# A change to a kernel

A Trainium2 kernel in raw Bass. Each change is traced through the code before it is run; then its result is given, and at the end why.

## The inputs

From the reference program:

~~~python
kernel_name = 'mk_gnn_preln_d2_gnn_r8_4a36c8'
~~~

The reference program's inputs, by name, type and shape:

~~~text
x: float32 [6250, 128]
src: int32 [100000]
dst: int32 [100000]
edge_type_16: int32 [100000]
L0_gnn_basis1: float32 [8, 128, 128]
L0_gnn_w_comp1: float32 [16, 8]
L0_gnn_loop_w1: float32 [128, 128]
L0_gnn_bias1: float32 [128]
L0_gnn_basis2: float32 [8, 128, 128]
L0_gnn_w_comp2: float32 [16, 8]
L0_gnn_loop_w2: float32 [128, 128]
L0_gnn_bias2: float32 [128]
L1_gnn_W1: float32 [128, 128]
L1_gnn_a1_src: float32 [4, 32]
L1_gnn_a1_dst: float32 [4, 32]
L1_gnn_b1: float32 [128]
L1_gnn_g1: float32 [128]
L1_gnn_beta1: float32 [128]
L1_gnn_W2: float32 [128, 128]
L1_gnn_a2_src: float32 [4, 32]
L1_gnn_a2_dst: float32 [4, 32]
L1_gnn_b2: float32 [128]
L1_gnn_g2: float32 [128]
L1_gnn_beta2: float32 [128]
~~~

## The kernel

This version passes the check below. Parts that the changes do not touch are left out, as marked.

~~~python
import concourse.bass as bass
from concourse import mybir
from contextlib import ExitStack
N = 6250
E = 100000
D = 128
NR = 16
NBAS = 8
P = 128
NW = 49
NPAD = NW * P
LASTROWS = N - (NW - 1) * P
RF = 112
TPR = 7
RL = TPR * P
NT = RF * TPR
NS = 832
NG = -(-E // P)
NGS = NG + NW - 1
# ... lines 20 to 28 stand in the diff
EVERY = 9
NK = (NS - 1 - FIRST) // EVERY + 1
# ... lines 31 to 33 left out
NSG = 16
BIG = 1.0e30
# ... lines 36 to 38 left out
HW = NW // 2
SLOW_STORES = (24, 30)
# ... lines 41 to 46 stand in the diff
NB = len(CLOSE) + 1
LASTK = CLOSE[-1][2]
WEIGHTS = {b + 1 + i: (j, i) for j, (b, _, _) in enumerate(CLOSE) for i in range(14)}
# ... lines 50 to 57 left out
NPAIR = (NW + 1) // 2
# ... lines 59 to 62 left out
def counted(text, first=1):
    return {name: first + i for i, name in enumerate(text.split())}
CONST = counted("ones zero ident iota identb hm0 hm1 hm2 hm3 hm negs ios tri sli")
# ... lines 66 to 76 stand in the diff
               " dcs pf pb als dx ff ll cl fe ep ee sc")
PREP = counted("tran0 tran1 tran2 ald0 tran3 ald1 tran4 ald2 tran5 ald3 tran6 ald4 tran7 ald5 ald6 ald7 dcr ft cc mt far")
A3V = counted("a0 r0 a1 r1 a2 LL AC0 AC1 AC2 AC3 AC4 AC5 AC6 AC7")
# ... lines 80 to 83 left out
    def __init__(self, sem, names, base=0):
        self.sem, self.names, self.base, self.n = sem, names, base, base
    def at(self, name, turn=0):
        return self.base + turn * len(self.names) + self.names[name]
# ... lines 88 to 91 left out
def build(nc, I, out, dbg=None):
    f32 = mybir.dt.float32
    i32 = mybir.dt.int32
# ... lines 95 to 99 left out
    with ctx:
        def sb(name, shape, dt=f32):
            return ctx.enter_context(nc.sbuf_tensor(name, shape, dt))
        def sem(name):
            return ctx.enter_context(nc.semaphore(name))
        Tt = [nc.dram_tensor(f"Ttab{l}", [NR * NROW, D], f32).ap() for l in range(2)]
        T2 = [nc.dram_tensor(f"Gtab{l}", [NROW, 132], f32).ap() for l in range(2)]
        X1D = nc.dram_tensor("X1D", [NROW, D], f32).ap()
# ... lines 108 to 116 stand in the diff
        IL = sb("IL", [P, NS])
        OFF = sb("OFF", [1, NS], i32)
# ... lines 119 to 127 stand in the diff
        negs = sb("negs", [1, 4])
        H = sb("H", [P, 4, P])
        lw = [sb(f"lw{l}", [P, P]) for l in range(2)]
        rb = [sb(f"rb{l}", [P, P]) for l in range(2)]
        wx = [sb(f"wx{l}", [P, CW]) for l in range(2)]
        wt = sb("wt", [P, 2, P])
        ab = sb("ab", [P, 2, 8])
        gcol = sb("gcol", [P, 2, 3])
# ... lines 136 to 142 stand in the diff
        rstd = sb("rstd", [P, NW])
# ... lines 144 to 150 stand in the diff
        LL = sb("LL", [1, 132])
        FF = sb("FF", [1, 132])
        PF = sb("PF", [1, 132])
        PB = sb("PB", [1, 132])
        ST = sb("ST", [1, 132])
        SB = sb("SB", [1, 132])
        left = sb("left", [1, 1], i32)
        CC = sb("CC", [1, 2, P])
# ... lines 159 to 165 stand in the diff
        mix_par = [sem(f"mix_params{l}") for l in range(2)]
        first_params, params = sem("first_params"), sem("params")
# ... lines 168 to 172 left out
        stats, scaled, stat_root = sem("layer_stats"), sem("layer_scale"), sem("layer_root")
        flagv, flagp = Steps(sem("flag_vector"), FLAGV), sem("flag_sum")
        ranked, sorted_ = sem("ranked"), sem("sorted")
        s_const, s_ready, s_row, s_rank, s_sc, s_back = (sem(f"sort_{n}") for n in ("const", "ready", "row", "rank", "scatter", "back"))
        tv, ta = Steps(sem("tables_vector"), TABV), Steps(sem("tables_scalar"), TABA)
        tp, tg = Steps(sem("tables_tensor"), TABP), Steps(sem("tables_gpsimd"), TABG)
        hn_made, hn_turned, hT_made = sem("hn_made"), sem("hn_turned"), sem("hT_made")
        row_mm, row_a, row_v, row_self = sem("row_products"), sem("row_evicted_scalar"), sem("row_evicted_vector"), sem("row_self")
# ... lines 181 to 187 stand in the diff
        out_norm = sem("out_norm")
        px, xw_made = sem("out_products"), sem("out_evicted")
# ... lines 190 to 192 left out
        rest_done = sem("rest_done")
        late = sem("late_cleared")
# ... lines 195 to 197 left out
        gat_mm, gat_add, gat_scale = sem("gat_products"), sem("gat_added"), sem("gat_scaled")
        endv, end_exp = Steps(sem("end_vector"), ENDV), sem("end_exp")
        o_sum, tail_clear = sem("end_weighed"), sem("tail_cleared")
        o_turned, ot_made, bst_made = sem("end_turned"), sem("end_transposed"), sem("bn_stats")
        bnv, bn_root = Steps(sem("bn_vector"), BNV), sem("bn_root")
        elu_parts, elu_made = sem("elu_parts"), sem("elu_made")
        pr_mm, pr_a, pr_v, t2_sem = sem("project_products"), sem("project_scalar"), sem("project_vector"), sem("t2")
        x3_sem = [sem(f"x3_{g}") for g in range(4)]
        y_turned, y_made, out_sem = sem("out_turned"), sem("out_summed"), sem("out")
        OFT, TIX = TIL[0:1, :], TIL[64:65, :].bitcast(mybir.dt.uint16)[:, 0:NS]
        XW, AC = XA[:, 0:52 * CW], XA[:, 52 * CW:2 * 52 * CW]
        xa2 = XA[:, :].rearrange("p (x c) -> p x c", x=2)
        hn, hT = H[:, 0:2, :], H[:, 2:4, :]
        acw = AC[:, :].rearrange("p (w c) -> p w c", c=CW)
        xww = XW[:, :].rearrange("p (w c) -> p w c", c=CW)
# ... lines 213 to 220 stand in the diff
        share = st6[:, :, :].rearrange("p w k -> p (w k)")[:, 0:NW * 4].rearrange("p (w h) -> p w h", h=4)
        wgt = GID[:, 0:2 * 52 * 4].bitcast(f32).rearrange("p (a e) -> p a e", a=2)
# ... lines 223 to 226 left out
        fsi, fdi, fri, fni = [x.bitcast(i32) for x in flat[0:4]]
        dF, sF, gF, lF, tF = flat[4:9]
        small = Gr[0:RF, 9 * RL:9 * RL + 64]
        iosS = Gr[:, 9 * RL + 64:9 * RL + 64 + NS]
# ... lines 231 to 248 stand in the diff
        RSTA, RSTD = (CC[0:1, k, 0:NW].bitcast(i32) for k in range(2))
        ODX, RSTX = SB[0:1, 0:NKP].bitcast(i32), CC[0:1, 0, NW:2 * NW].bitcast(i32)
# ... lines 251 to 264 left out
        TB = [Sr[:, (j + 1) * 2048:(j + 2) * 2048] for j in range(3)]
        X0 = Sr[:, SRR * P:SRR * P + NW * P]
        x3 = X0.rearrange("p (w f) -> p w f", f=P)
# ... lines 268 to 274 stand in the diff
        REST = E - (RF - 1) * RL
        MIX_BANK = (0, 2, 3, 4)
# ... lines 277 to 282 left out
        def v3(t):
            return t.rearrange("p (h s) -> p h s", h=4)
# ... lines 285 to 297 left out
        def registers(e, name, n):
            return [e.alloc_register(f"{name}_{j}") for j in range(n)]
        def off(e, reg, top):
            return e.snap(reg, min_val=0, max_val=top)
        TBV = []
        for u in range(NW + NTURN):
            TBV.append((TBV[u - 3] if u >= 3 else 0) + (32 if u in SLOW_STORES else 16))
        def wait_store(e, u):
# ... lines 306 to 311 stand in the diff
            return [make(k) for k in range(k0, k0 + TAIL)]
        def finish(x):
            for _ in x:
                pass
        def rank(e):
            flagged = e.alloc_register("unsorted")
            e.reg_load(flagged, flag[0:1, 0:1])
            with e.If_ne(flagged, 0):
# ... lines 320 to 324 left out
                def one_row(r):
                    e.sem_inc(s_ready, 1)
# ... lines 327 to 350 left out
                e.sem_inc(s_rank, 1)
            e.nop().then_inc(ranked, 1)
        def rows(e):
            flagged = e.alloc_register("unsorted")
            e.reg_load(flagged, flag[0:1, 0:1])
            with e.If_ne(flagged, 0):
                with e.Fori(0, RF - 1) as r:
                    e.wait_ge(s_ready, 1)
                    e.sem_clear(s_ready)
                    e.dma_start(f_db.bitcast(i32), i_dst[bass.ds(r * RL, RL)].partition_broadcast(RF)).then_inc(s_row, 16)
                e.wait_ge(s_ready, 1)
                e.sem_clear(s_ready)
                e.dma_start(f_db[:, 0:REST].bitcast(i32), i_dst[(RF - 1) * RL:E].partition_broadcast(RF)).then_inc(s_row, 16)
        def reorder(e):
            flagged = e.alloc_register("unsorted")
            e.reg_load(flagged, flag[0:1, 0:1])
            with e.If_ne(flagged, 0):
# ... lines 368 to 374 left out
                e.sem_inc(s_const, 1)
                e.wait_ge(s_rank, 1)
                with e.Fori(0, RL) as j:
# ... lines 378 to 380 left out
                    for k in range(3):
                        e.indirect_dma_start(out=SRT[k][0:RF * RL, :], out_offset=bass.IndirectOffsetOnAxis(ap=f_one[:, 0:1], axis=0),
                                             in_=f_one[:, 1 + k:2 + k], in_offset=None).then_inc(s_sc, 16)
# ... lines 384 to 516 left out
        def turn_parts(e, k, to):
            rows, sums = (parts_of(k)[:, x, :] for x in range(2))
# ... lines 519 to 532 left out
        def tables_vector(e):
            def then(ins, name):
                tv.done(ins, name)
            def after(name):
                e.wait_ge(tv.sem, tv.at(name))
            e.wait_ge(sorted_, 1)
            then(e.tensor_copy(dF, fdi), "dF")
            then(e.tensor_copy(sF, fsi), "sF")
# ... lines 541 to 556 left out
            e.wait_ge(tp.sem, tp.at("rp"))
# ... lines 558 to 570 left out
            for b in range(TPR):
                if b:
                    after(f"pm{b - 1}")
                then(e.tensor_scalar(out=selt, in0=iosS[0:RF, :], scalar1=cs[:, b:b + 1], scalar2=None, op0=ALU.is_ge), f"sel{b}")
                after(f"sel{b}")
# ... lines 576 to 591 stand in the diff
            yield
            e.wait_ge(const, CONST["sli"])
            then(e.tensor_scalar(out=slh, in0=sli, scalar1=6, scalar2=6, op0=ALU.arith_shift_right, op1=ALU.arith_shift_left), "slh")
            after("slh")
            then(e.tensor_copy(slk[:, 0:TPR], slh), "slk")
            then(e.tensor_scalar(out=sli, in0=sli, scalar1=TG - 1, scalar2=None, op0=ALU.bitwise_and), "sli")
            after("sli")
            then(e.tensor_copy(slb[:, 0:TPR], sli), "slb")
            then(e.tensor_scalar(out=wbi, in0=wb, scalar1=1024.0, scalar2=None, op0=ALU.add), "wbi")
            after("wbi")
            then(e.tensor_scalar(out=wbi, in0=wbi, scalar1=7, scalar2=7, op0=ALU.arith_shift_right, op1=ALU.arith_shift_left), "wbs")
            after("wbs")
            then(e.tensor_copy(wb2[:, 0:7], wbi), "wb2")
            then(e.tensor_scalar(out=wbf, in0=wb, scalar1=1024.0, scalar2=None, op0=ALU.add), "wbf")
            after("wbf")
            then(e.tensor_tensor(wb2[:, 7:14], wbf, wb2[:, 0:7], ALU.subtract), "wb2l")
# ... lines 608 to 610 left out
            for h in range(2):
# ... lines 612 to 615 left out
                e.wait_ge(ta.sem, ta.at(f"dst{h}"))
# ... lines 617 to 619 left out
            for h in range(2):
                e.wait_ge(ta.sem, ta.at(f"oft{h}"))
# ... lines 622 to 657 left out
            then(e.tensor_copy(RSTW, PWK[:, 0:NW]), "rstw")
            then(e.tensor_scalar(out=RSTA, in0=PWK[:, 0:NW], scalar1=float(CW), scalar2=None, op0=ALU.mult), "rsta")
# ... lines 660 to 665 stand in the diff
            then(e.memset(CONT[:, :], -BIG), "cont0")
            e.wait_ge(ta.sem, ta.at("kl1"))
            then(e.tensor_tensor(PFR[:, :], PBR[:, :], DST[0:1, :], ALU.not_equal), "pfr")
            after("cont0")
            then(e.tensor_tensor(CONT[:, 1:NS], PBR[:, 0:NS - 1], DST[0:1, 1:NS], ALU.not_equal), "cont1")
# ... lines 671 to 679 stand in the diff
                    then(e.tensor_scalar(out=ab[:, l, 4 * k:4 * k + 4], in0=hm[:, :], scalar1=acol[:, l, k:k + 1], scalar2=None, op0=ALU.mult), f"{n}{l}")
                yield
        def onward_vector(e, k, wregs):
            u = NW + k
            if k % 8 == 0:
                e.wait_ge(tv.sem, tv.at("rstd"))
# ... lines 686 to 699 left out
        def outward_vector(e, k, wregs, xregs):
# ... lines 701 to 710 left out
            e.scalar_tensor_tensor(
                out=XT[k % 3], in0=AC[:, bass.ds(off(e, wregs[k % 8], 50 * CW), P)], scalar=0.0,
                in1=X0[:, bass.ds(off(e, xregs[k % 8], (NW - 1) * P), P)], op0=ALU.max, op1=ALU.add).then_inc(x1_made, 1)
            yield
            e.wait_ge(x1_made, k + 1)
            e.bn_stats(st6[:, j, :], XT[k % 3]).then_inc(out_norm, 1)
            e.wait_ge(out_norm, 2 * k + 1)
            e.bn_aggr(mv[:, j, :], st6[:, j, :]).then_inc(out_norm, 1)
            e.wait_ge(out_norm, 2 * k + 2)
            e.tensor_scalar(out=rstd[:, j:j + 1], in0=mv[:, j, 1:2], scalar1=EPS, scalar2=None, op0=ALU.add).then_inc(out_var, 1)
# ... lines 721 to 733 left out
        def vector(e):
# ... lines 735 to 738 left out
            e.memset(acw[:, NW - 1, 0:D], 0.0).then_inc(ready, 1)
            for t, v in ((fsi, 0), (fri, 0)):
                e.memset(t, v).then_inc(ready, 1)
            e.wait_ge(const, CONST["ident"])
            mixv.done(e.tensor_reduce(out=mkb, in_=ident[:, :].rearrange("p (b h) -> p b h", b=NBAS), axis=AX, op=ALU.add), "mkb")
            mixv.done(e.tensor_reduce(out=mkh, in_=ident[:, :].rearrange("p (b h) -> p h b", b=NBAS), axis=AX, op=ALU.add), "mkh")
            e.wait_ge(mixv.sem, mixv.at("mkh"))
            for l in range(2):
                w3 = (hn[:, 0, :], pen[:, 0:P])[l].rearrange("p (r b) -> p r b", b=NBAS)
                e.wait_ge(mix_par[l], 32)
                mixv.done(e.tensor_tensor(w3, wc[:, l, :].rearrange("p (r b) -> p r b", b=NBAS),
                                          mkb.unsqueeze(1).to_broadcast([P, NR, NBAS]), ALU.mult), f"w{l}")
                e.wait_ge(mixv.sem, mixv.at(f"w{l}"))
                mixv.done(e.tensor_reduce(out=wcb[l], in_=w3, axis=AX, op=ALU.add), f"c{l}")
                e.wait_ge(mixv.sem, mixv.at(f"c{l}"))
                mixv.done(e.tensor_tensor(wdg[l].rearrange("p (r h) -> p r h", h=16), wcb[l].unsqueeze(2).to_broadcast([P, NR, 16]),
                                          mkh.unsqueeze(1).to_broadcast([P, NR, 16]), ALU.mult), f"wdg{l}")
# ... lines 756 to 764 stand in the diff
                e.tensor_scalar(out=rstd[:, sl], in0=mv[:, sl, 1], scalar1=EPS, scalar2=None, op0=ALU.add).then_inc(scaled, 1)
            def scale(g):
# ... lines 767 to 770 left out
                e.scalar_tensor_tensor(out=nb[:, sl], in0=mv[:, sl, 0], scalar=-1.0, in1=rstd[:, sl], op0=ALU.mult, op1=ALU.mult).then_inc(scaled, 1)
# ... lines 772 to 776 left out
            flagv.done(e.tensor_copy(dF, fdi), "dF")
# ... lines 778 to 788 left out
            for w in range(-1, NW):
# ... lines 790 to 793 left out
                for k in (1, 3):
# ... lines 795 to 797 left out
                    e.tensor_copy(TB[w % 3][:, k * 512:(k + 1) * 512], B[k][:, :]).then_inc(row_v, 1)
# ... lines 799 to 801 left out
                e.tensor_tensor(acw[:, w, 0:D], B[4][:, 0:P], rb[0][:, :], ALU.add).then_inc(row_v, 1)
# ... lines 803 to 810 left out
            for L in range(2):
                if L == 0:
                    e.wait_ge(params, PARAMS)
                    e.wait_ge(tv.sem, tv.at("rstd"))
                    e.wait_ge(row_v, 3 * NW)
                    e.wait_ge(tg.sem, tg.at("of31"))
                    e.wait_ge(ta.sem, ta.at("oft1"))
# ... lines 818 to 878 left out
                e.nop().then_inc(rest_done, 1)
            e.memset(pen[:, :], -BIG).then_inc(late, 1)
            e.memset(FF[:, :], -BIG).then_inc(late, 1)
# ... lines 882 to 887 stand in the diff
            T = L * NC
            adv = xww[:, 0:NW, 132:136]
# ... lines 890 to 896 stand in the diff
            av(e.tensor_copy(a3w[:, 0:NW, 0, :], adv), "a0")
# ... lines 898 to 906 left out
            e.wait_ge(tv.sem, tv.at("rows"))
            e.wait_ge(ta.sem, ta.at("wx1"))
            def prep(c):
                t = T + c
                c0 = c * CH
                def then(ins, name):
                    pv.done(ins, name, t)
                def after(name, back=0):
# ... lines 915 to 921 stand in the diff
                    if k < 8:
                        for s in range(c0 + 4 * k, c0 + 4 * k + 4):
# ... lines 924 to 933 left out
                e.wait_ge(pa.sem, pa.at("dx", t))
# ... lines 935 to 991 left out
                then(e.tensor_tensor(zz[:, 0, :], zz[:, 0, :], zz[:, 1, :], ALU.subtract), "sb")
# ... lines 993 to 1138 left out
            e.bn_stats(acw[:, NW - 1, P:P + 6], acw[:, NW - 1, 0:LASTROWS]).then_inc(bst_made, 1)
# ... lines 1140 to 1154 left out
            for k in range(1, len(CK) + 2):
# ... lines 1156 to 1164 left out
                if L == 0:
                    for q in range(a // 2, (b + 1) // 2):
                        if q not in PAIRS_A:
                            w0, w1 = 2 * q, min(2 * q + 2, NW)
                            e.wait_ge(pr_mm, q + 1)
                            e.tensor_copy(XW[:, w0 * CW:w1 * CW], B[q % 8][:, 0:(w1 - w0) * CW]).then_inc(pr_v, 1)
# ... lines 1171 to 1175 left out
        def tables_scalar(e):
            def then(ins, name):
                ta.done(ins, name)
            def half(name, dst, h, width=P):
                e.wait_ge(tp.sem, tp.at(f"{name}{h}"))
                then(e.copy(dst[:, hsl[h]], B[7][0:width, 0:HS]), f"{name}{h}")
            for _ in range(17):
                yield
            for k, (b0, b1) in enumerate(((0, 4), (4, TPR))):
                e.wait_ge(tp.sem, tp.at(f"gid{k}"))
# ... lines 1186 to 1194 left out
            for h in range(2):
                e.wait_ge(tp.sem, tp.at(f"oft{h}"))
                then(e.copy(TIL[0:64, hsl[h]], B[7][0:64, 0:HS]), f"oft{h}")
# ... lines 1198 to 1207 stand in the diff
            yield
            half("il", IL, 1)
            yield
            e.wait_ge(tv.sem, tv.at("rstd"))
# ... lines 1212 to 1220 left out
        def onward_scalar(e, k, aregs, dregs):
            u = NW + k
            if k % 8 == 0:
                e.wait_ge(tv.sem, tv.at("rstd"))
# ... lines 1225 to 1229 left out
            e.activation(hn[:, u % 2, :], AC[:, bass.ds(off(e, aregs[k % 8], 50 * CW), P)], ACT.Relu).then_inc(hn_made, 1)
            yield
            yield
            for i in range(5):
                if i < 4:
# ... lines 1235 to 1237 left out
                    e.copy(TB[u % 3][:, i * 512:(i + 1) * 512], B[3 + (5 * k + i) % 2][:, :]).then_inc(row_a, 1)
                else:
                    e.wait_ge(row_a, 2 * NW + 4 * k + 4)
                    wait_store(e, u - 1)
                    e.dma_start(rows_of(1, bass.ds(off(e, dregs[k % 8], NPAD), P)), TB[u % 3]).then_inc(tb_sem[u % 3], 16)
                yield
        def outward_scalar(e, k, aregs, dregs):
# ... lines 1245 to 1255 left out
            e.dma_start(X1D[bass.ds(rd, P), :], XT[k % 3]).then_inc(x1_sem[k % 3], 16)
# ... lines 1257 to 1261 left out
            e.activation(hn[:, j, :], XT[k % 3], ACT.Relu, bias=nb[:, j:j + 1], scale=rstd[:, j:j + 1]).then_inc(hn_made, 1)
# ... lines 1263 to 1267 left out
            e.copy(XW[:, bass.ds(off(e, aregs[k % 8], NW * CW), CW)], B[3 + k % 2][:, 0:CW]).then_inc(xw_made, 1)
            if k >= 3:
                e.wait_ge(tg_sem[k % 3], 16 * (k // 3))
            e.copy(STG[k % 3], B[3 + k % 2][:, 0:132]).then_inc(xw_made, 1)
# ... lines 1272 to 1275 left out
            e.dma_start(T2[0][bass.ds(off(e, dregs[k % 8], NPAD), P), :], STG[k % 3]).then_inc(tg_sem[k % 3], 16)
            yield
        apos = {"add": 0, "self": 0}
        def scalar(e):
# ... lines 1280 to 1298 left out
            def normed(u):
# ... lines 1300 to 1303 left out
                e.activation(hn[:, u % 2, :], acw[:, u, 0:D], ACT.Relu, bias=nb[:, u:u + 1], scale=rstd[:, u:u + 1]).then_inc(hn_made, 1)
# ... lines 1305 to 1311 left out
            e.wait_ge(mixv.sem, mixv.at("c0"))
            normed(0)
            normed(1)
            for w in range(NW):
                for k in (0, 2):
# ... lines 1317 to 1321 left out
                    e.copy(TB[w % 3][:, k * 512:(k + 1) * 512], B[k][:, :]).then_inc(row_a, 1)
# ... lines 1323 to 1363 left out
                gat_scalar(e, L, (aregs, dregs))
# ... lines 1365 to 1375 stand in the diff
                    e.wait_ge(pp.sem, pp.at(name, t - back))
                def vector_done(name, back=0):
                    e.wait_ge(pv.sem, pv.at(name, t - back))
                for k in range(12):
                    g = k - 1
                    if 0 <= g < 8:
                        o = ((c0 + 4 * g) % SR) * P
                        e.wait_ge(sel_made, L * NS + c0 + 4 * g + 4)
# ... lines 1384 to 1389 left out
                    if 0 <= g < 8:
# ... lines 1391 to 1395 left out
                        then(e.copy(sts[:, g % 2, :], B[3 + g % 2][:, 0:256].bitcast(bf16)), f"evac{g}")
# ... lines 1397 to 1409 stand in the diff
                    vector_done("s1", 1)
                then(e.copy(dx[:, :], B[6][:, 0:2 * P]), "dx")
# ... lines 1412 to 1445 left out
            def turned_rows(k):
                n = L * NTURN + k
                if n == 0:
                    e.wait_ge(tv.sem, tv.at("rstd"))
# ... lines 1450 to 1479 left out
            for k in range(len(CK) + 2):
# ... lines 1481 to 1491 left out
                if k >= 2 and L == 0:
                    for q in PAIRS_A:
                        if q // 2 == k - 2:
                            e.wait_ge(pr_mm, q + 1)
                            e.copy(XW[:, 2 * q * CW:(2 * q + 2) * CW], B[q % 8][:, 0:2 * CW]).then_inc(pr_a, 1)
        def tables_tensor(e):
            def then(ins, name):
                tp.done(ins, name)
            def select(name, parts, free, *made):
                for h in range(2):
                    for s_, event in (*made, free):
                        e.wait_ge(s_.sem, s_.at(event))
                    n = 0
                    for lhs in parts:
                        for b in range(TPR):
                            n += 1
                            mm = e.matmul(B[7][:, 0:HS], lhs(b), Pm[:, b, h * HS:(h + 1) * HS], start=n == 1, stop=n == TPR * len(parts))
                    then(mm, f"{name}{h}")
                    free = (ta, f"{name}0")
                    yield
            def f3(x):
                return lambda b: flat3(x)[:, b, :]
# ... lines 1514 to 1518 left out
            e.wait_ge(tv.sem, tv.at("cin"))
# ... lines 1520 to 1522 left out
            e.wait_ge(tv.sem, tv.at("gid"))
            e.wait_ge(mixa, 8)
            for k, (b0, b1) in enumerate(((0, 4), (4, TPR))):
                if k:
                    e.wait_ge(ta.sem, ta.at("gid0"))
# ... lines 1528 to 1533 left out
            for h in range(2):
                if h:
                    e.wait_ge(tv.sem, tv.at("il0"))
                else:
                    e.wait_ge(ta.sem, ta.at("dst1"))
                    e.wait_ge(tv.sem, tv.at("wb2l"))
# ... lines 1540 to 1543 left out
                yield
            yield from select("oft", [lambda b: slk[:, b:b + 1].to_broadcast([RF, P]), lambda b: slb[:, b:b + 1].to_broadcast([RF, P])],
# ... lines 1546 to 1553 stand in the diff
            yield
            for l in range(2):
                e.wait_ge(ta.sem, ta.at("wx0" if l else "kl1"))
                then(e.transpose(B[7][:, 0:P], wx[l][:, 0:P], ident[:, :]), f"wt{l}")
                e.wait_ge(ta.sem, ta.at(f"wt{l}"))
                e.wait_ge(tv.sem, tv.at(f"ad{l}"))
                then(e.matmul(B[7][:, 0:8], wt[:, l, :], ab[:, l, :], start=True, stop=True), f"wx{l}")
                yield
        def turned(e, u):
# ... lines 1563 to 1565 left out
            e.transpose(B[5 + u % 2][:, 0:P], hn[:, u % 2, :], ident[:, :]).then_inc(hn_turned, 1)
        def onward_tensor(e, k):
# ... lines 1568 to 1571 left out
            for i in range(5):
# ... lines 1573 to 1587 left out
                else:
                    e.matmul(B[bk][:, 0:P], hT[:, u % 2, :], lw[1][:, :], start=True, stop=True).then_inc(row_mm, 1)
                yield
        def outward_tensor(e, k):
# ... lines 1592 to 1602 left out
            if k == 0:
                e.wait_ge(ta.sem, ta.at("wx0"))
            e.matmul(B[3 + k % 2][:, 0:CW], hT[:, u % 2, :], wx[0][:, :], start=True, stop=True).then_inc(px, 1)
            yield
            yield
        def tensor(e):
            pregs = [registers(e, f"t{k}", 16) for k in range(2)]
            kregs = [registers(e, f"tile{k}", 16) for k in range(2)]
            def mix(l, k):
                half, c = k // 2, k % 2
# ... lines 1613 to 1665 left out
                    e.wait_ge(ta.sem, ta.at("oft1"))
# ... lines 1667 to 1706 left out
        def gat_tensor(e, L, pregs):
# ... lines 1708 to 1711 left out
            def prep(c):
                t = T + c
                c0 = c * CH
                def then(ins, name):
                    pp.done(ins, name, t)
# ... lines 1717 to 1840 left out
        def gpsimd(e):
# ... lines 1842 to 1868 left out
            for l in range(2):
                n = str(l + 1)
                for dst, src in ((lw[l][:, :], I["L0_gnn_loop_w" + n]), (rb[l][:, :], row(I["L0_gnn_bias" + n])),
# ... lines 1872 to 1876 left out
                    e.dma_start(dst, src).then_inc(params, 16)
# ... lines 1878 to 1880 left out
            e.memset(XW[:, 50 * CW:52 * CW], 0.0).then_inc(tail_clear, 1)
            tg.done(e.memset(AC[:, NW * CW:52 * CW], 0.0), "ac")
            e.wait_ge(tv.sem, tv.at("cs"))
            tg.done(e.affine_select(out=small[:, 62:63], in_=ones[0:RF, 0:1], compare_op=ALU.not_equal, fill=BIG, base=-(RF - 1),
                                    pattern=[[0, 1]], channel_multiplier=1), "lastsel")
            for h in range(2):
                e.wait_ge(tv.sem, tv.at(f"il{h}"))
                tg.done(e.tensor_scalar(out=PBR[0:1, hsl[h]], in0=IL[0:1, hsl[h]], scalar1=float(NW), scalar2=None, op0=ALU.min), f"pb{h}")
                e.wait_ge(tg.sem, tg.at(f"pb{h}"))
                tg.done(e.tensor_scalar(out=OFF[0:1, hsl[h]], in0=PBR[0:1, hsl[h]], scalar1=float(CW), scalar2=None, op0=ALU.mult), f"off{h}")
                tg.done(e.tensor_scalar(out=OF3[0:1, hsl[h]], in0=PBR[0:1, hsl[h]], scalar1=12.0, scalar2=None, op0=ALU.mult), f"of3{h}")
            for L in range(2):
                if L == 0:
                    for u in range(NW - 3, NW):
                        wait_store(e, u)
                    e.wait_ge(ta.sem, ta.at("oft1"))
                    e.wait_ge(tv.sem, tv.at("dl1"))
                else:
                    e.wait_ge(rest_done, 1)
                for sn in range(NG):
                    n = L * NG + sn
                    if n >= NSG:
                        wait_gather(e, n - NSG)
                    back = sn - TG + NS - NT
                    if back >= 0:
                        e.wait_ge(slot_mm, L * NS + back + 1)
                    e.indirect_dma_start(
                        out=Gr[:, (sn + 1) % TG * P:((sn + 1) % TG + 1) * P], out_offset=None, in_=Tt[L][:, :],
                        in_offset=bass.IndirectOffsetOnAxis(ap=GID[:, sn:sn + 1], axis=0)).then_inc(gat[n % NSG], 16)
            for L in range(2):
# ... lines 1911 to 1928 stand in the diff
                    g = G3(c, 0, 128)[:, 8 * k:8 * k + 8, :].rearrange("p s (h f) -> p s h f", h=4)
                    w = G3(c, 128, 132)[:, 8 * k:8 * k + 8, :].unsqueeze(3).to_broadcast([P, 8, 4, 32])
                    e.tensor_tensor(g, g, w, ALU.mult).then_inc(wei_g, 1)
        def relay(e, L):
            for t in range(NG):
                wait_gather(e, L * NG + t)
# ... lines 1935 to 1941 stand in the diff
                e.dma_start(t[RF - 1:RF, 0:r], src[o + (RF - 1) * RL:E].rearrange("(p j) -> p j", p=1)).then_inc(sem_, 16)
            def x_load(k):
                e.dma_start(acw[:, k * XC:(k + 1) * XC, 0:D], I["x"][k * XC * P:(k + 1) * XC * P, :].rearrange("(w p) f -> p w f", p=P)).then_inc(x_sem[k], 16)
# ... lines 1945 to 1948 left out
            e.dma_start(lw[0][:, :], I["L0_gnn_loop_w1"]).then_inc(first_params, 16)
# ... lines 1950 to 1953 left out
            e.dma_start(acw[0:LASTROWS, NW - 1, 0:D], I["x"][(NW - 1) * P:N, :]).then_inc(x_sem[3], 16)
# ... lines 1955 to 1959 left out
            for w in range(NW):
                e.wait_ge(row_a, 2 * w + 2)
                e.wait_ge(row_v, 3 * w + 2)
                e.dma_start(rows_of(0, slice(w * P, (w + 1) * P)), TB[w % 3]).then_inc(tb_sem[w % 3], 16)
# ... lines 1964 to 1966 left out
                if w in SLOW_STORES:
                    l = SLOW_STORES.index(w)
                    e.dma_start(rows_of(l, slice(NPAD, NROW)), TB[0]).then_inc(tb_sem[0], 16)
            relay(e, 0)
            e.wait_ge(tv.sem, tv.at("rstd"))
            rest(e, rest_store, "rs")
            e.wait_ge(rest_done, 1)
            e.dma_start(x3[:, 0:NW - 1, :], I["x"][0:(NW - 1) * P, :].rearrange("(w p) f -> p w f", p=P)).then_inc(x2_sem, 16)
            e.wait_ge(x0_clear, 1)
# ... lines 1976 to 1987 stand in the diff
                e.dma_start(XS[:, w0:w1, :], X1D[w0 * P:w1 * P].rearrange("(w p) f -> p w f", p=P)).then_inc(x3_sem[g], 16)
            for k, (a, b) in enumerate(CK):
# ... lines 1990 to 1998 left out
        def _(e):
            vector(e)
        @block.scalar
        def _(e):
            scalar(e)
        @block.tensor
        def _(e):
            tensor(e)
        @block.gpsimd
        def _(e):
            gpsimd(e)
        @block.sync
        def _(e):
# ... lines 2012 to 2030 left out
~~~

## The check

Each version is built for the chip and then run in the instruction-level simulator with its race detector on. The run must end, and the outputs must be finite and agree with the reference within bounds. A version can fail by a data race, a semaphore race, a deadlock, NaN or inf, wrong values, a read of memory that it has not written, or a refusal by the build. The simulator fills memory that was never written with NaN and refuses most reads of bytes that still belong to an earlier tile. The race detector takes semaphore waits and drains, with what follows from them, as order. Queue order serves between TensorE's matmuls and transposes, except in the row-tile case below; on another engine it does not order a compute instruction's write after an earlier compute instruction's read, whatever the distance. It also counts as data races, when nothing orders them, two engines on one PSUM bank and 32-partition quadrant, reads included; two matmuls from different row tiles of one tiling mode into one bank and quadrant; and two Pool instructions in which different Q7 cores both read or both write the same 16 partitions, the cores being counted from each operand's start partition. A wait on an engine's compute instruction covers its earlier compute instructions. Most reads of SBUF or PSUM bytes last written under another tensor's name are refused, padding included.

## Change 1, to the kernel above

~~~diff
--- before.py
+++ after.py
@@ -20,9 +20,12 @@
 CH = 32
 NC = NS // CH
 CW = 136
-GR = 96
+GR = 64
 SR = 64
 TG = 64
+TW = 132
+TQ = 4
+NTQ = 8
 SRR = 15
 NROW = NPAD + P
 FIRST = 96
@@ -41,6 +44,7 @@
 RGCN_BANKS = ((0, 1, 2), (0, 1, 2, 7))
 PARAMS = 224
 XC = 16
+NST = 33
 SG = 8
 CLOSE = ((239, 0, 17), (399, 17, 34), (558, 34, 52), (668, 52, 64))
 PLACES = (0, 3, 6, 9, 16, 19, 22, 25)
@@ -66,11 +70,11 @@
 FLAGV = counted("dF tF lF sum flag")
 MIXV = counted("mkb mkh w0 c0 wdg0 w1 c1 wdg1")
 TABV = counted("dF sF gF tF lF wf0 wf1 wff nwc cin rs ce cs wb cemax " + " ".join(f"sel{b} pm{b}" for b in range(TPR)) +
-               " ti0 th0 tl0 ti1 th1 tl1 lb gid slh slk sli slb wbi wbs wb2 wbf wb2l il0 dl0 il1 dl1 ofs0 tix0 ofs1 tix1"
+               " ti0 th0 tl0 lb gid slh slk sli slb wbi wbs wb2 wbf wb2l il0 dl0 il1 dl1 ofs0 tix0 ofs1 tix1"
                " av avc cnt0 cnt ge pwk pwk1 win win1 win2 ord owr odr odx left pwl rstw rsta rstx rstd"
-               " cont0 pfr cont1 cont pbr rows as0 ad0 as1 ad1")
-TABA = counted("gid0 gid1 dst0 dst1 oft0 oft1 src0 src1 il0 il1 kl0 kl1 wt0 wx0 wt1 wx1")
-TABP = counted("rp gid0 gid1 dst0 dst1 w0 w1 oft0 oft1 src0 src1 il0 il1 kl0 kl1 wt0 wx0 wt1 wx1")
+               " src cont0 pfr cont1 cont pbr rows as0 ad0 as1 ad1")
+TABA = counted("gid0 gid1 dst0 dst1 oft0 oft1 il0 il1 kl0 kl1 wt0 wx0 wt1 wx1")
+TABP = counted("rp gid0 gid1 dst0 dst1 w0 w1 oft0 oft1 il0 il1 kl0 kl1 wt0 wx0 wt1 wx1")
 TABG = counted("ac lastsel pb0 off0 of30 pb1 off1 of31")
 PREV = counted("ad ne pF pm pL s1 s2 s7 s6 c9 c8 ta tb R tc td te tz m1 m2 z1 mi lz sb")
 PREA = counted("cast0 cast1 cast2 evac0 cast3 evac1 cast4 evac2 cast5 evac3 cast6 evac4 cast7 evac5 evac6 evac7"
@@ -108,9 +112,9 @@
         Wd = [nc.dram_tensor(f"Wrel{l}", [NR, P, P], f32).ap() for l in range(2)]
         SRT = [nc.dram_tensor(f"sorted{k}", [RF * RL + 1, 1], i32).ap() for k in range(3)]
         XA = sb("XA", [P, 2 * 52 * CW])
-        Gr = sb("Gr", [P, GR * CW])
+        Gr = sb("Gr", [P, GR * CW + TG * TW])
         Sr = sb("Sr", [P, SR * P])
-        SRC = sb("SRC", [P, NS], i32)
+        SRC = sb("SRC", [P, NT], i32)
         GID = sb("GID", [P, NS], i32)
         DL = sb("DL", [P, NS])
         DST = sb("DST", [P, NS])
@@ -119,9 +123,7 @@
         TIL = sb("TIL", [P, NS], i32)
         OF3 = sb("OF3", [1, NS], i32)
         flag = sb("flag", [1, 1], i32)
-        CONT = sb("CONT", [1, NS + 1])
-        PFR = sb("PFR", [1, NS])
-        PBR = sb("PBR", [1, NS])
+        ROWS = sb("ROWS", [96, NS + 1])
         ident = sb("ident", [P, P])
         iota = sb("iota", [P, P])
         ones = sb("ones", [P, P])
@@ -136,7 +138,7 @@
         acol = sb("acol", [P, 2, 2])
         hm = sb("hm", [P, 4])
         wc = sb("wc", [P, 2, NR * NBAS])
-        st6 = sb("st6", [P, NW, 6])
+        st6 = sb("st6", [P, NST, 6])
         bmv = sb("bmv", [P, 2])
         bsc = sb("bsc", [P, 5])
         mv = sb("mv", [P, NW, 2])
@@ -144,7 +146,6 @@
         nb = sb("nb", [P, NW])
         identb = sb("identb", [P, P], bf16)
         A3 = sb("A3", [P, 50 * 12], bf16)
-        ar = sb("ar", [P, 2, NW * 4])
         pen = sb("pen", [P, 129])
         cols = sb("cols", [P, 2])
         scs = sb("scs", [P, 4])
@@ -159,7 +160,7 @@
         r2 = sb("r2", [1, 2, 4])
         l2 = sb("l2", [1, 2, 4])
         fa = sb("fa", [1, 4])
-        hold = sb("hold", [P, 4 * RL + 48])
+        hold = sb("hold", [P, 2048])
         B = [ctx.enter_context(nc.psum_tensor(f"B{i}", [P, 512], f32)) for i in range(8)]
         const, ready = sem("const"), sem("cleared")
         flat_dst, flat_sem = sem("flat_dst"), sem("flat")
@@ -181,7 +182,9 @@
         tb_sem = [sem(f"tb{j}") for j in range(3)]
         gat = [sem(f"gather{i}") for i in range(NSG)]
         built_v = sem("selection_made")
-        landed = [sem(f"landed{l}") for l in range(2)]
+        landed = [sem(f"landed{l}") for l in range(4)]
+        tiles = [[sem(f"tiles{l}_{i}") for i in range(NTQ)] for l in range(2)]
+        spread = [sem(f"spread{i}") for i in range(NSG)]
         slot_mm, slot_add = sem("slot_products"), sem("slot_added")
         x2_sem, x0_clear = sem("x2"), sem("x0_cleared")
         x1_made, out_var, out_root, out_nb = sem("x1_made"), sem("out_var"), sem("out_root"), sem("out_scale")
@@ -213,8 +216,11 @@
         sbf = hold[:, 0:512].bitcast(bf16).rearrange("p (i e) -> p i e", i=2)
         sts = hold[:, 512:1024].bitcast(bf16).rearrange("p (i e) -> p i e", i=2)
         FB, MM, zz, dc = (hold[:, 1024 + 256 * k:1280 + 256 * k].rearrange("p (i e) -> p i e", i=2) for k in range(4))
-        dx = hold[:, 2048:2304]
-        penF, penL, ads = (hold[:, 2304 + 128 * k:2432 + 128 * k] for k in range(3))
+        dx = DST[:, 0:256]
+        penF, penL, ads = (DST[:, 256 + 128 * k:384 + 128 * k] for k in range(3))
+        CONT, PBK, PFK = ROWS[0:1, :], ROWS[32:33, 0:NS], ROWS[64:65, 0:NS]
+        PBR, PFR = XW[0:1, 4096:4096 + NS], XW[0:1, 4096 + NS:4096 + 2 * NS]
+        TILES = Gr[:, GR * CW:GR * CW + TG * TW]
         rl = Gr[:, NPAD:NPAD + 2048].rearrange("p (i j e) -> p i j e", i=2, j=2)
         fin = GID[:, 0:4 * 52 * 4].bitcast(f32).rearrange("p (k e) -> p k e", k=2)
         largest = wt[:, :, :].rearrange("p a b -> p (a b)")[:, 0:NW * 4].rearrange("p (w h) -> p w h", h=4)
@@ -231,18 +237,20 @@
         tri = Gr[0:RF, 9 * RL + 64 + NS:9 * RL + 64 + NS + RF]
         selt = Gr[0:RF, 9 * RL + 64 + NS + RF:9 * RL + 64 + 2 * NS + RF]
         Pm = Gr[0:RF, 10000:10000 + TPR * NS // 2].bitcast(bf16).rearrange("p (b s) -> p b s", b=TPR)
-        spb = [hold[0:RF, k * (RL // 2):(k + 1) * (RL // 2)].bitcast(bf16) for k in range(6)]
-        spi = hold[0:RF, 3 * RL:4 * RL].bitcast(i32)
-        wbi = hold[0:RF, 4 * RL:4 * RL + 7].bitcast(i32)
-        wbf = hold[0:RF, 4 * RL + 7:4 * RL + 14]
-        wb2 = hold[0:RF, 4 * RL + 14:4 * RL + 28].bitcast(bf16)
-        slb = hold[0:RF, 4 * RL + 28:4 * RL + 32].bitcast(bf16)
-        sli = hold[0:RF, 4 * RL + 32:4 * RL + 39].bitcast(i32)
-        slh = hold[0:RF, 4 * RL + 39:4 * RL + 46].bitcast(i32)
+        EB = 10000 + TPR * NS // 2
+        spb = [Gr[0:RF, EB + k * (RL // 2):EB + (k + 1) * (RL // 2)].bitcast(bf16) for k in range(3)]
+        EI = EB + 3 * RL // 2
+        spi = Gr[0:RF, EI:EI + RL].bitcast(i32)
+        wbi = Gr[0:RF, EI + RL:EI + RL + 7].bitcast(i32)
+        wbf = Gr[0:RF, EI + RL + 7:EI + RL + 14]
+        wb2 = Gr[0:RF, EI + RL + 14:EI + RL + 28].bitcast(bf16)
+        slb = Gr[0:RF, EI + RL + 28:EI + RL + 32].bitcast(bf16)
+        sli = Gr[0:RF, EI + RL + 32:EI + RL + 39].bitcast(i32)
+        slh = Gr[0:RF, EI + RL + 39:EI + RL + 46].bitcast(i32)
         slk = small[:, 0:4].bitcast(bf16)
         wfi, wff = small[:, 0:14].bitcast(i32), small[:, 14:28]
         cin, cs, ce, wb, nwc = (small[:, 28 + 7 * k:35 + 7 * k] for k in range(5))
-        lb = spb[4]
+        lb = spb[2]
         gid3 = GID[:, 0:NT].rearrange("p (t b) -> p b t", b=TPR)
         AV, CNT, PWK = SB[0:1, 0:NKP], ST[0:1, 0:NKP + 1], LL[0:1, 0:NKP]
         ORD, OWR, ODR = (x[0:1, 0:NKP].bitcast(i32) for x in (FF, PF, PB))
@@ -268,7 +276,7 @@
         XT = [Gr[:, TG * P + j * P:TG * P + (j + 1) * P] for j in range(3)]
         STG = [Gr[:, (TG + 3) * P + j * 132:(TG + 3) * P + (j + 1) * 132] for j in range(3)]
         a3w = A3[:, :].rearrange("p (w k h) -> p w k h", k=3, h=4)
-        art = [ar[:, k, :].rearrange("p (w h) -> p w h", h=4) for k in range(2)]
+        art = [GID[:, k * 4 * NW:(k + 1) * 4 * NW].bitcast(f32).rearrange("p (w h) -> p w h", h=4) for k in range(2)]
         OT = Gr[:, 0:NPAD]
         XS = Sr[:, 0:NW * P].rearrange("p (w f) -> p w f", f=P)
         i_dst = I["dst"]
@@ -306,6 +314,10 @@
             e.wait_ge(tb_sem[u % 3], TBV[u])
         def wait_gather(e, n):
             e.wait_ge(gat[n % NSG], 16 * (n // NSG + 1))
+        def wait_tiles(e, L, g):
+            e.wait_ge(tiles[L][g % NTQ], 16 * TQ * (g // NTQ) + 16 * min(TQ, NG - TQ * g))
+        def wait_spread(e, n):
+            e.wait_ge(spread[n % NSG], 16 * (n // NSG + 1))
         def wait_root(e, sem_, k):
             e.wait_ge(sem_, k)
         def turns_of(k0, make):
@@ -576,16 +588,13 @@
                 then(e.scalar_tensor_tensor(out=Pm[:, b, :], in0=iosS[0:RF, :], scalar=ce[:, b:b + 1], in1=selt,
                                             op0=ALU.is_lt, op1=ALU.mult), f"pm{b}")
                 yield
-            for k, (src_i, src_f) in enumerate(((fdi, dF), (fsi, sF))):
-                if k:
-                    after("tl0")
-                then(e.tensor_scalar(out=spi, in0=src_i, scalar1=7, scalar2=7, op0=ALU.arith_shift_right, op1=ALU.arith_shift_left), f"ti{k}")
-                yield
-                after(f"ti{k}")
-                then(e.tensor_copy(spb[2 * k], spi), f"th{k}")
-                after(f"th{k}")
-                then(e.tensor_tensor(spb[2 * k + 1], src_f, spb[2 * k], ALU.subtract), f"tl{k}")
-                yield
+            then(e.tensor_scalar(out=spi, in0=fdi, scalar1=7, scalar2=7, op0=ALU.arith_shift_right, op1=ALU.arith_shift_left), "ti0")
+            yield
+            after("ti0")
+            then(e.tensor_copy(spb[0], spi), "th0")
+            after("th0")
+            then(e.tensor_tensor(spb[1], dF, spb[0], ALU.subtract), "tl0")
+            yield
             then(e.tensor_copy(lb, lF), "lb")
             then(e.scalar_tensor_tensor(out=gF, in0=sF, scalar=float(NR), in1=gF, op0=ALU.mult, op1=ALU.add), "gid")
             yield
@@ -660,6 +669,8 @@
             then(e.tensor_scalar(out=RSTX, in0=PWK[:, 0:NW], scalar1=float(NW - 1), scalar2=float(P), op0=ALU.min, op1=ALU.mult), "rstx")
             then(e.tensor_scalar(out=RSTD, in0=PWK[:, 0:NW], scalar1=float(P), scalar2=None, op0=ALU.mult), "rstd")
             yield "early"
+            e.wait_ge(ta.sem, ta.at("gid1"))
+            then(e.tensor_scalar(out=SRC[:, :], in0=GID[:, 0:NT], scalar1=4, scalar2=None, op0=ALU.arith_shift_right), "src")
             for _ in range(5):
                 yield
             after("rstd")
@@ -671,9 +682,9 @@
             after("cont1")
             then(e.tensor_scalar(out=CONT[:, 1:NS], in0=CONT[:, 1:NS], scalar1=-BIG, scalar2=None, op0=ALU.mult), "cont")
             after("cont")
-            then(e.scalar_tensor_tensor(out=PBR[:, :], in0=PFR[:, :], scalar=-BIG, in1=CONT[:, 1:NS + 1], op0=ALU.mult, op1=ALU.add), "pbr")
+            then(e.scalar_tensor_tensor(out=PBK[:, :], in0=PFR[:, :], scalar=-BIG, in1=CONT[:, 1:NS + 1], op0=ALU.mult, op1=ALU.add), "pbr")
             after("pbr")
-            then(e.scalar_tensor_tensor(out=PFR[:, :], in0=PFR[:, :], scalar=-BIG, in1=CONT[:, 0:NS], op0=ALU.mult, op1=ALU.add), "rows")
+            then(e.scalar_tensor_tensor(out=PFK[:, :], in0=PFR[:, :], scalar=-BIG, in1=CONT[:, 0:NS], op0=ALU.mult, op1=ALU.add), "rows")
             e.wait_ge(const, CONST["hm"])
             for l in range(2):
                 for k, n in enumerate(("as", "ad")):
@@ -756,9 +767,9 @@
             def measure(w):
                 if w % XC == 0:
                     e.wait_ge(x_sem[w // XC], 16)
-                e.bn_stats(st6[:, w, :], acw[:, w, 0:D]).then_inc(stats, 1)
+                e.bn_stats(st6[:, w % NST, :], acw[:, w, 0:D]).then_inc(stats, 1)
                 e.wait_ge(stats, 2 * w + 1)
-                e.bn_aggr(mv[:, w, :], st6[:, w, :]).then_inc(stats, 1)
+                e.bn_aggr(mv[:, w, :], st6[:, w % NST, :]).then_inc(stats, 1)
             def variance(g):
                 sl = slice(SG * g, min(SG * g + SG, NW))
                 e.wait_ge(stats, 2 * sl.stop)
@@ -882,6 +893,7 @@
             e.memset(PF[:, :], -BIG).then_inc(late, 1)
             e.memset(PB[:, :], -BIG).then_inc(late, 1)
             e.memset(A3[:, :], 0.0).then_inc(late, 1)
+            e.tensor_scalar(out=OFT, in0=OFT, scalar1=TW / P, scalar2=None, op0=ALU.mult).then_inc(late, 1)
             for L in range(2):
                 gat_vector(e, L, vregs, (wregs, xregs))
         def gat_vector(e, L, vregs, turns):
@@ -890,7 +902,7 @@
             def av(ins, name):
                 a3v.done(ins, name, L)
             if L == 0:
-                e.wait_ge(late, 5)
+                e.wait_ge(late, 6)
             else:
                 e.wait_ge(pr_a, len(PAIRS_A))
                 e.wait_ge(pr_v, NPAIR - len(PAIRS_A))
@@ -915,7 +927,7 @@
                     e.wait_ge(pv.sem, pv.at(name, t - back))
                 for k in range(12):
                     if c == 0 and k < 8:
-                        wait_gather(e, 2 * NG + L * NGS + 3 * k)
+                        wait_spread(e, L * NGS + 3 * k)
                         if L and k == 0:
                             e.wait_ge(elu_parts, 26 * L)
                         av(e.memset(AC[:, k * ACP:(k + 1) * ACP], 0.0), f"AC{k}")
@@ -1198,10 +1210,6 @@
                 yield
             yield
             yield "early"
-            half("src", SRC, 0)
-            yield
-            half("src", SRC, 1)
-            yield
             e.wait_ge(tg.sem, tg.at("of31"))
             e.wait_ge(tv.sem, tv.at("dl1"))
             half("il", IL, 0)
@@ -1365,11 +1373,11 @@
         def gat_scalar(e, L, wregs):
             T = L * NC
             if L == 0:
-                e.wait_ge(late, 5)
+                e.wait_ge(late, 6)
             def prep(c):
                 t = T + c
                 c0 = c * CH
-                n0 = 2 * NG + L * NGS + c0
+                end = (L * NGS) + min(c0 + CH, NGS)
                 def then(ins, name):
                     pa.done(ins, name, t)
                 def tensor_done(name, back=0):
@@ -1397,13 +1405,13 @@
                     yield
                 if t:
                     tensor_done("dcr", 1)
-                then(e.copy(v3(dc[:, 0, :]), DST[:, c0:c0 + CH].unsqueeze(1).to_broadcast([P, 4, CH])), "dcs")
+                then(e.copy(v3(dc[:, 0, :]), DL[:, c0:c0 + CH].unsqueeze(1).to_broadcast([P, 4, CH])), "dcs")
                 if t:
                     vector_done("s6", 1)
-                then(e.copy(v3(PF[:, :])[:, :, 1:33], PFR[:, c0:c0 + CH].unsqueeze(1).to_broadcast([1, 4, CH])), "pf")
-                then(e.copy(v3(PB[:, :])[:, :, 0:32], PBR[:, c0:c0 + CH].unsqueeze(1).to_broadcast([1, 4, CH])), "pb")
-                for n in range(n0 + NSG, min(n0 + 2 * NSG, 2 * NG + (L + 1) * NGS)):
-                    wait_gather(e, n)
+                then(e.copy(v3(PF[:, :])[:, :, 1:33], PFK[:, c0:c0 + CH].unsqueeze(1).to_broadcast([1, 4, CH])), "pf")
+                then(e.copy(v3(PB[:, :])[:, :, 0:32], PBK[:, c0:c0 + CH].unsqueeze(1).to_broadcast([1, 4, CH])), "pb")
+                for n in range(end - NSG, end):
+                    wait_spread(e, n)
                 then(e.copy(v3(dc[:, 1, :]), G3(c, 128, 132).rearrange("p s h -> p h s")), "als")
                 tensor_done("dcr")
                 if t:
@@ -1546,8 +1554,7 @@
                               (tv, "il1"), (tv, "slb"))
             yield
             yield "early"
-            yield from select("src", [f3(spb[2]), f3(spb[3])], (ta, "oft1"), (tv, "tl1"))
-            yield from select("il", [f3(lb)], (ta, "src1"), (tv, "lb"))
+            yield from select("il", [f3(lb)], (ta, "oft1"), (tv, "lb"))
             for h in range(2):
                 e.wait_ge(ta.sem, ta.at("kl0" if h else "il1"))
                 then(e.matmul(B[7][0:1, 0:HS], ident[:, P - 1:P], DST[:, hsl[h]], start=True, stop=True), f"kl{h}")
@@ -1911,18 +1918,24 @@
                 T = L * NC
                 if L == 0:
                     e.wait_ge(rest_done, 2)
-                    e.wait_ge(ta.sem, ta.at("src1"))
+                    e.wait_ge(tv.sem, tv.at("src"))
                 else:
                     e.wait_ge(pr_mm, NPAIR)
                     e.wait_ge(t2_sem, 16 * len(STORED))
-                for s in range(NGS):
-                    n = 2 * NG + L * NGS + s
-                    wait_gather(e, n - NSG)
-                    if s >= GR:
-                        e.wait_ge(gat_mm, L * NS + s - GR + 1)
+                for t in range(NG):
+                    g = t // TQ
+                    if t % TQ == TQ - 1 and g:
+                        wait_tiles(e, L, g - 1)
+                        e.sem_inc(landed[2 + L], TQ)
+                    back = t - TG + NGS - NG
+                    if back >= 0:
+                        wait_spread(e, L * NGS + back)
                     e.indirect_dma_start(
-                        out=Gr[:, (s % GR) * CW:(s % GR) * CW + 132], out_offset=None, in_=T2[L][0:NPAD][:, :],
-                        in_offset=bass.IndirectOffsetOnAxis(ap=SRC[:, s:s + 1], axis=0)).then_inc(gat[n % NSG], 16)
+                        out=TILES[:, (t + 1) % TG * TW:((t + 1) % TG + 1) * TW], out_offset=None, in_=T2[L][0:NPAD][:, :],
+                        in_offset=bass.IndirectOffsetOnAxis(ap=SRC[:, t:t + 1], axis=0)).then_inc(tiles[L][g % NTQ], 16)
+                for g in range((NG + 1) // TQ - 1, -(-NG // TQ)):
+                    wait_tiles(e, L, g)
+                    e.sem_inc(landed[2 + L], min(TQ, NG - TQ * g))
                 c = NC - 1
                 e.wait_ge(pa.sem, pa.at("ee", T + c))
                 for k in range(1, 4):
@@ -1935,7 +1948,21 @@
                 e.sem_inc(landed[L], 1)
             for t in range(NG, NT):
                 e.sem_inc(landed[L], 1)
+        def to_slots(e, L, kregs, oregs):
+            for s in range(NGS):
+                n = L * NGS + s
+                if s % 16 == 0:
+                    e.reg_load(kregs, TIX[:, s:s + 16])
+                    e.reg_load(oregs, OFT[0:1, s:s + 16])
+                if n >= NSG:
+                    wait_spread(e, n - NSG)
+                if s >= GR:
+                    e.wait_ge(gat_mm, L * NS + s - GR + 1)
+                e.wait_ge(landed[2 + L], kregs[s % 16])
+                o = off(e, oregs[s % 16], (TG - 1) * TW)
+                e.dma_start(Gr[:, s % GR * CW:s % GR * CW + TW], TILES[:, bass.ds(o, TW)]).then_inc(spread[n % NSG], 16)
         def sync(e):
+            kregs, oregs = registers(e, "tile", 16), registers(e, "place", 16)
             def flat_load(t, name, o, sem_):
                 src, r = I[name], REST - o
                 e.dma_start(t[0:RF - 1, :], src[o:o + (RF - 1) * RL].rearrange("(p j) -> p j", j=RL)).then_inc(sem_, 16)
@@ -1976,12 +2003,17 @@
             e.dma_start(x3[0:LASTROWS, NW - 1, :], I["x"][(NW - 1) * P:N, :]).then_inc(x2_sem, 16)
             relay(e, 1)
             rest(e, rest2_store, "r2s")
+            e.wait_ge(rest_done, 2)
+            e.wait_ge(late, 6)
+            to_slots(e, 0, kregs, oregs)
             for w0, w1 in STORED:
                 q = (w1 + 1) // 2
                 if pairs_by_scalar(q):
                     e.wait_ge(pr_a, pairs_by_scalar(q))
                 e.wait_ge(pr_v, q - pairs_by_scalar(q))
                 e.dma_start(T2[1][0:NPAD].rearrange("(w p) c -> p w c", p=P)[:, w0:w1, :], xww[:, w0:w1, 0:132]).then_inc(t2_sem, 16)
+            e.wait_ge(pr_mm, NPAIR)
+            to_slots(e, 1, kregs, oregs)
             for g in range(4):
                 w0, w1 = 16 * g, min(16 * g + 16, NW)
                 e.wait_ge(gat_mm, 2 * NS)
~~~

### Trace

1. Hunks in order.
 - Constants: GR 96→64; new TW=132, TQ=4, NTQ=8, NST=33.
 - Event lists lose ti1, th1, tl1 and the scalar and tensor src events; TABV gains `src`.
 - Gr grows and SRC shrinks. CONT, PFR and PBR become ROWS plus XW views. st6 and hold shrink, and `ar` goes.
 - Semaphores: landed has four entries; `tiles` and `spread` are new.
 - Views: dx, penF, penL and ads move into DST, the spb/spi/wbi group into Gr, and `art` into GID.
 - Vector: one split removed, SRC taken from GID by a shift, new row outputs, st6 ring, OFT scaled (late 5→6), pacing on `spread`.
 - Scalar and tensor: src selects removed, dcs from DL, waits on `spread`.
 - Pool gathers whole tiles into TILES; sync copies them to slots in `to_slots`.

2. Space, in 4-byte words per partition.
 - XA 14144, Gr 8704+8448=17152, Sr 8192, SRC 784 make 40272.
 - GID, DL, DST, IL, OFF, TIL, OF3 add 7·832=5824: 46096.
 - flag 1, ROWS 833, three constants 384: 47314.
 - negs through wc add 1842: 49156. st6 198 through scs add 900: 50056.
 - Six 132-word rows, left, CC, r2, l2, fa and hold 2048 add 3117: 53173 words, or 212692 bytes.
 - The Trainium skill (SBUF) gives 224 KiB less 16 KiB of scratch, about 208 KiB. At most 300 bytes remain, so the unpadded sum fits. Padding each tensor to 32 bytes would give 53288 words, which is over. No printed line fixes the padding, so this stays a residual risk.

3. View bounds. EB=10000+7·416=12912. Three spb views of 392 end at EI=14088, spi ends at 14872, and the last view at 14918, below 17152. hold views end at 2048. DST views end at 640 of 832. art ends at 392 of 832. `share` takes 196 words of 198 in st6. PBR and PFR end at 4096+1664=5760, inside XW's 7072. All are inside.

4. Does st6 reuse race? `bn_stats(st6[:, w % NST, :])` at w=33 overwrites entry 0. The previous measure waited for stats 2·32+1=65, past aggregation 0's count of 2. The reuse at w=48 hits entry 15, equally covered.

5. Do XW writes destroy PBR or PFR early? Tiles 30 to 42 of XW cover those columns. The outward copy into XW follows `px`. Tensor first waits `ta.at("wx0")`; that follows tp wx0, which waits tv `ad0`. The count of `ad0` lies after `rows`, the last reader of PFR. The chain closes. The Pool memset starts at column 6800, apart from them.

6. Row operands. PBK is partition 32 and PFK partition 64, while their inputs XW[0:1] and ROWS[0:1] both start at partition 0. The two SBUF inputs share a quadrant, so the VectorE hang condition in the Trainium skill does not arise. Scalar copies one partition of each to PF and PB. They are written in full (832 columns) before `rows` is counted. `CONT` is filled by cont0 first.

7. Is SRC right? `gF = sF*NR + gF` makes GID = src·16 + relation, and a right shift by 4 gives src. The vector waits ta gid1. SRC has 784 columns and Pool reads 0 to 781 after `tv.at("src")`. The TABV order, rstd, src, cont0, matches the emission order. The old src select is no longer needed, because gathers are now by tile.

8. Is DL a fair replacement for DST in dcs? Slots repeat whole tiles, and DL is DST shifted by the slot's window base by its name and event order; the forming line is left out. Equality between edges inside one slot survives a constant shift. The comparisons that used DST's rows are finished in `pfr` and `cont1` before dx overwrites DST.

9. Tile semaphores. NG=782, NGS=830. At t=7 group 0 is awaited and landed becomes 4; at t=779 group 193 is awaited. The closing range is range(194, 196): groups 194 and 195 add 4 and 2, total 782. Group 195 waits on entry 3 for 64·24+32; 24 earlier groups used that entry, so the value is exact. Group g+8 starts at t=4g+32, after group g was awaited at 4g+7, so one wait cannot be met by a mixture. The skill's warning that DMAs sharing one semaphore may fill each other's count is met, as the full group sum is awaited.

10. Can a slot ask for more than 782? Tile 782 begins at slot 782+48=830 if the slot number is tile plus window, as the sizes NS=NT+48 suggest. `to_slots` stops at 829, so the largest threshold is then 782. The table arithmetic is partly left out.

11. Tile ring reuse. back = t−64+48 = t−16. Gather t=64 overwrites tile 0's place (tile t sits in (t+1)%64). Tile 0 can serve slots up to 48, and 48 has been awaited. First wait: t=16 needs slot 0, which needs landed 1, and landed is already 12. Last: t=781 needs slot 765, whose tile is at most 765, threshold 766; landed is 776 after t=779. No cycle between Pool and sync.

12. Slot ring of 64. Slot 64 waits gat_mm for slot 0. Prep of chunk c+1 needs slots to 32c+63, and those need gat_mm through 32c, meaning chunks before c. One chunk of lookahead runs; two would hang. SR=64 already allows two chunks only. The tensor main loop is left out, though nothing printed shows a lookahead of two. Chunk 25 waits spreads 814 to 829; slots 830 and 831 hold the finite rows of 766 and 767.

13. `spread`: sync waits n−16 before reusing an entry, so only one DMA per entry is in flight. Scalar's `range(end - NSG, end)` covers all sixteen. Layer 1 continues at 830, matching `L * NGS + back`.

14. OFT. `TW / P`=1.03125 turns 128k into 132k exactly, in fp32, at most 8316=(TG−1)·TW. Sync waits `late` 6 before its register load. Tensor's older reads of OFT belong to a layer finished by rest_done 2. Both late waits in gat were raised to 6.

15. Regions across phases. TILES starts at 8704 and overlaps STG (to 8972), Pm and the new table views. Pool waits rest_done 2; vector had waited kl1, later than the last select, and T2 must be stored before it is gathered. In layer 1 sync waits pr_mm NPAIR, so OT is read; rl ends at 8320, below TILES. Layer 0's copies are complete, as chunk 25 awaited them.

16. art in GID overlaps fin and wgt. The row gathers that index GID completed before rest_done 2. For layer 1 the readers of fin precede pr_mm, awaited through pr_a and pr_v. The exact art lines are left out.

17. Removed yields: vector, scalar and tensor each lose two. `select("il")` now waits oft1, and scalar's il waits dl1 and of31, all produced earlier. Vector's table steps also come two turns sooner against scalar's fixed `range(17)`. The row turns between are partly unseen; no printed wait closes a cycle.

18. Forecast: no printed line yields a certain fault. The remaining doubts are the small space margin, the turn alignment of step 17 and lookahead in step 12. The riskiest new access is Pool's overwrite of a tile still being copied by sync; `wait_spread(e, L * NGS + back)` closes it. A pass is the likelier result.

Verdict before the run: it passes the check (chance of passing: 70 in 100).

### Result

The version was refused by the build.

~~~text
AssertionError: ran out of SBUF while allocating tensor hold (dt.float32[128, 2048]); need 8192B, have 7888B (base=221456, top=229344)
  line 2060, in kernel: build(nc, args, out)
  line 163, in build: hold = sb("hold", [P, 2048])
  line 106, in sb: return ctx.enter_context(nc.sbuf_tensor(name, shape, dt))
~~~

## Trying a fix

Step 2 left this as its residual risk: padding overruns the space. `hold` needs 8192 bytes; between base 221456 and top 229344 only 7888 remain, 304 short. By the message's figures 76 words are missing, and `hold` can give up more than that. `DST` has 192 columns unused by the gat views, so repacking those views suffices.

~~~diff
--- before.py
+++ after.py
@@ -161,5 +161,5 @@
         l2 = sb("l2", [1, 2, 4])
         fa = sb("fa", [1, 4])
-        hold = sb("hold", [P, 2048])
+        hold = sb("hold", [P, 1920])
         B = [ctx.enter_context(nc.psum_tensor(f"B{i}", [P, 512], f32)) for i in range(8)]
         const, ready = sem("const"), sem("cleared")
@@ -216,7 +216,8 @@
         sbf = hold[:, 0:512].bitcast(bf16).rearrange("p (i e) -> p i e", i=2)
         sts = hold[:, 512:1024].bitcast(bf16).rearrange("p (i e) -> p i e", i=2)
-        FB, MM, zz, dc = (hold[:, 1024 + 256 * k:1280 + 256 * k].rearrange("p (i e) -> p i e", i=2) for k in range(4))
+        FB, MM = (hold[:, 1024 + 256 * k:1280 + 256 * k].rearrange("p (i e) -> p i e", i=2) for k in range(2))
+        zz, dc = (DST[:, 256 + 256 * k:512 + 256 * k].rearrange("p (i e) -> p i e", i=2) for k in range(2))
         dx = DST[:, 0:256]
-        penF, penL, ads = (DST[:, 256 + 128 * k:384 + 128 * k] for k in range(3))
+        penF, penL, ads = (hold[:, 1536 + 128 * k:1664 + 128 * k] for k in range(3))
         CONT, PBK, PFK = ROWS[0:1, :], ROWS[32:33, 0:NS], ROWS[64:65, 0:NS]
         PBR, PFR = XW[0:1, 4096:4096 + NS], XW[0:1, 4096 + NS:4096 + 2 * NS]
~~~

`hold` now takes 7680 bytes of 7888. Its views end at column 1920, those in `DST` at 768 of 832, and none of these gat views overlap. `dcs` becomes an early write into `DST`; the scalar engine has by then waited for `kl1` and `wx1`, and `wx1` follows `ad1`, hence `cont1`. A left-out view of `hold` past column 1920, or a second fault behind the refusal such as a race or a deadlock in the new copies, remains the risk. Chance of passing: 62 in 100.

The patched version deadlocked.

~~~text
DeadlockException: Deadlock detected!
simulate(): machine quiescent with 12 timeline(s) still parked — deadlock:
  Core 0: PE waits for DVE, DVE waits for PE.
  The program has branches, so an instruction said to be still to come may never run.
  Core 0: PE is stuck at I-66345 (EventSemaphore, just before kernel.py:1654): hT_made (Sem138) is 22 and must be >= 23. DVE I-1913 (TensorCopy, kernel.py:540) would add 1, but comes 4 instructions after I-1907, where DVE is stuck; 192 more instructions would add to it.
  Core 0: DVE is stuck at I-1907 (TensorScalarPtr, kernel.py:623): tables_tensor (Sem134) is 5 and must be >= 6. PE I-66370 (Matmult, kernel.py:1550) would add 1, but comes 20 instructions after I-66345, where PE is stuck; 11 more instructions would add to it.
  Core 0: ACT is stuck at I-53691 (EventSemaphore, just before kernel.
~~~

### A second try, on top of the first

The first fault is gone: the build passes, and a deadlock it hid shows. PE waits for `hT_made` 23, which a later VectorE copy would give; VectorE waits for `tables_tensor` 6, where TABP puts `w0`, behind PE's stuck wait. ACT's entry is cut. The table steps are interleaved with row turns by `yield`. Dropping the `src` split took two yields from the vector steps before the `w0` wait, likely that of `il0`, while PE's steps before `w0` kept theirs. So VectorE asks for `w0` two turns early. After `yield "early"` the slip is reversed: tensor and scalar lost two yields, so tensor asks for `ad0` two turns before vector, still behind `range(5)`, makes it. A repair can restore the old turn of every step; empty yields in all three places do.

~~~diff
--- before.py
+++ after.py
@@ -597,4 +597,6 @@
             then(e.tensor_tensor(spb[1], dF, spb[0], ALU.subtract), "tl0")
             yield
+            yield
+            yield
             then(e.tensor_copy(lb, lF), "lb")
             then(e.scalar_tensor_tensor(out=gF, in0=sF, scalar=float(NR), in1=gF, op0=ALU.mult, op1=ALU.add), "gid")
@@ -1212,4 +1214,6 @@
             yield
             yield "early"
+            yield
+            yield
             e.wait_ge(tg.sem, tg.at("of31"))
             e.wait_ge(tv.sem, tv.at("dl1"))
@@ -1556,4 +1560,6 @@
             yield
             yield "early"
+            yield
+            yield
             yield from select("il", [f3(lb)], (ta, "oft1"), (tv, "lb"))
             for h in range(2):
~~~

Each engine's table steps again fall on the turns they had in the passing kernel, so `w0` and `ad0` are asked for no earlier than before. Six empty yields add no instruction, count or byte. The one added vector wait, for `gid1`, concerns a step made long before. What remains is the untested later part: the tile gathers, the copies of `to_slots`, and views in reused space, where a race or stale bytes could still show. Chance of passing: 66 in 100.

The patched version passed the check.

The run confirms that the build accepts the layout and that no deadlock, race or wrong value remains in the simulator; the patched version was not run on a chip. The patch cures both faults. It keeps the change whole and gives up only the shorter turn schedule: the freed turns stay empty. The yields after `"early"` were not tested alone, and `il0` as the stuck step rests on left-out lines, as the try's "likely" says. What the engines do at `yield "early"` is left out too, so the reversed slip after it is inferred.

## Why change 1 failed

Two rules decide the case. The first is the allocator's: every `sb` tensor is laid down in turn and must end below the top. The kernel before the change fitted because `Gr` was 4096 words narrower; the shrunk and dropped tensors give back 3784 words, so the change adds 312 words net, 1248 bytes, by the printed shapes. Repacking the late views of `hold` into the dead columns of `DST` recovers 128 of them, which suffices.

The second rule concerns turns. Every engine runs its own instructions in order, and each `yield` fixes how many row turns come between two table steps. A wait placed earlier on one engine than the signal it needs on another can block the row turn which that other engine needs to reach the signal. Before the change, the two yields of the `src` split stood in front of vector's wait on `w0`, and tensor reached `w0` in time.

On a chip. The build refuses this version, so no program exists and nothing reaches a chip.

The trace in hindsight. Step 2 reached the right place and closed it the wrong way. Its raw total, 53173 words or 212692 bytes, recounts correctly, and so does its rounded total, 53288 words, over the limit of about 208 KiB. It then said "the unpadded sum fits" and kept the overrun as a residual risk. With many odd sizes, among them `flag` of 1 word, `ROWS` of 833 and six rows of 132, the rounded total was the better one to forecast from. The message's shortage is 304 bytes; no printed line fixes the padding, so the 32-byte rounding remains an assumption.

Step 17 also stood at the right place. It counted two lost yields on each of three engines, saw vector come two turns sooner against scalar, and found that "no printed wait closes a cycle"; step 18 kept the alignment as a doubt and still forecast a pass. Vector was not compared with tensor: vector loses its two before `yield "early"`, scalar and tensor after it. Equal totals therefore do not keep the engines level, and the wait on `w0` came two turns too soon.

Step 18 then leaned on the later steps, though a refusal by the build comes before any race they examine.

Step 3 has wrong numbers, though its conclusion holds. It took `RL` as 784, but `RL` is 7·128 = 896, so `EI` is 14256 and the last view ends at 15198, still below 17152.

To carry over. When a change resizes SBUF tensors and the raw byte sum leaves only a few hundred bytes, allow for padding in each tensor, for example by rounding it up to 32 bytes, and sum again. If that total passes the limit, expect a refusal by the build. When a step is dropped from interleaved generators, count the yields before each cross-engine wait on every engine, not only their totals.
